# Modulated windowed-attention block followed by a top-2 mixture of eight experts

A Trainium2 kernel in raw Bass, and a series of changes to it. Each change is traced through the code, then its result is given.

The kernel runs eight batches of 256 tokens through modulated normalisation, windowed attention and a residual, then scatters each token's row to its two chosen experts' regions in `routed`. A second phase, `over_slots`, pipelines 40 tiles of 128 rows through the expert matmuls in the stages "x", "h", "t" and "y", and stores the results by rank in `ranked`. Each engine has its own instruction stream, and counting semaphores order the engines and the vector engine's dependent steps (`link`). The eight PSUM banks are shared: `bank[0]` serves attention scores in the batch loop, then slot transposes as `XT_BANK`. The last batch's finishing work (`finish`, `finish_a` to `finish_c`) runs as an `aside` inside the first slot steps, and the slot table is built in an early and a late part.

## The inputs

The reference program's inputs, by name, type and shape:

~~~text
L0_attn_x: float32 [8, 256, 128]
L0_attn_w_qkv: float32 [128, 384]
L0_attn_w_out: float32 [128, 128]
L0_ffn_Wg: float32 [8, 128]
L0_ffn_W1: float32 [8, 352, 128]
L0_ffn_W3: float32 [8, 352, 128]
L0_ffn_W2: float32 [8, 128, 352]
L0_c: float32 [8, 128]
L0_wmod: float32 [128, 768]
~~~

## The kernel

This version passes the check below. Parts that the changes do not touch are left out, as marked.

~~~python
from contextlib import ExitStack
import concourse.bass as bass
from concourse import mybir
F32 = mybir.dt.float32
BF16 = mybir.dt.bfloat16
I32 = mybir.dt.int32
U32 = mybir.dt.uint32
ALU = mybir.AluOpType
ACT = mybir.ActivationFunctionType
AX_X = mybir.AxisListType.X
P = 128
B, S, D = 8, 256, 128
H, W = 16, 64
HD = D // H
E, TOPK, HID = 8, 2, 352
EPS = 1e-5
NT = B * S // P
TOKENS = B * S
REGION = TOKENS + P
N_ROWS = E * REGION + P
N_SLOTS = -(-(TOPK * TOKENS // P + E - 1) // 4) * 4
N_EARLY = ((B - 2) * TOPK * S - E * (P - 1)) // P
N_LATE = N_SLOTS - N_EARLY
PAY = D + 1
HIDP = 384
KT = HIDP // P
WE = 2 * HID + KT * D
LANE = 40
WIN = W + S
OUT_OF_RANGE = 1.0e6
MASKED = -1.0e30
CF = {}
CR = {}
CB = {}
def _columns(table, names):
    at = 0
    for name, n in names:
        table[name] = (at, at + n)
        at += n
    return at
N_CF = _columns(CF, [("ident", P), ("headmask", H), ("iota8", E), ("base8", E), ("tokid", 2 * NT),
                     ("padrow", PAY), ("half", NT)])
N_CR = _columns(CR, [("steps", E * NT), ("tri8", E * E), ("slot", N_LATE * E), ("region", E)])
N_CB = _columns(CB, [("ident", P), ("before", P), ("ones", P), ("region", E), ("mask0", 4 * P), ("mask1", 4 * W)])
def build(nc, x, c_t, wqkv, wout, wmod, wg_t, we, cf, cr, cb, out):
    routed = nc.dram_tensor("routed", [N_ROWS, PAY], F32, kind="Internal").ap()
    ranked = nc.dram_tensor("ranked", [TOPK * TOKENS, D], F32, kind="Internal").ap()
    mod_rows = nc.dram_tensor("mod_rows", [B, 4 * D], F32, kind="Internal").ap()
    with ExitStack() as ctx:
        def sb(name, shape, dt=F32):
            return ctx.enter_context(nc.sbuf_tensor(name, shape, dt))
        def sem(name):
            return ctx.enter_context(nc.semaphore(name))
        bank = [ctx.enter_context(nc.psum_tensor(f"bank{i}", [P, 512], F32)) for i in range(8)]
        S_BANK = bank[0:3]
        PT_BANK = bank[3]
        O_BANK = bank[4]
        M = bank[5:8]
        XT_BANK, H1_BANK, H3_BANK = bank[0], bank[1:3], bank[3:5]
        GT_BANK, Y_BANK = (bank[5], bank[7]), bank[6]
# ... lines 61 to 101 left out
        pay = [sb(f"pay{i}", [P, 2, TOPK, PAY]) for i in range(2)]
        h2_t = sb("h2_t", [P, 2, P])
        sc8 = sb("sc8", [P, 2, E])
        top8 = sb("top8", [P, 2, 8])
        ix8 = sb("ix8", [P, 2, 8], U32)
        top_v = sb("top_v", [P, NT, TOPK])
        hot = sb("hot", [P, 2, TOPK, E])
        hot_b = sb("hot_b", [P, 2, E], BF16)
        hot_2 = sb("hot_2", [P, E], BF16)
        hot_sum = sb("hot_sum", [P, E], BF16)
        junk = sb("junk", [P, 2, TOPK, E])
        row_u = [sb(f"row_u{i}", [P, 2 * TOPK], U32) for i in range(2)]
        ends = sb("ends", [1, E])
        n_e = sb("n_e", [1, E])
        cmp_e = sb("cmp_e", [1, E, NT])
        tiles_e = sb("tiles_e", [1, E])
        cum_m = sb("cum_m", [1, E, E])
        cum_e = sb("cum_e", [1, E])
        taken = sb("taken", [1, 1 + E])
        used = sb("used", [1, E + 1])
        jump = sb("jump", [1, E])
        hop = sb("hop", [1, E])
        ge = sb("ge", [1, N_LATE, E])
        ge_t = sb("ge_t", [1, N_LATE, E])
        slot_e = sb("slot_e", [1, N_LATE])
        slot_t = sb("slot_t", [1, N_LATE])
        table = sb("table", [1, 2 * N_SLOTS + E], I32)
        xt_in = [sb(f"xt_in{i}", [P, PAY]) for i in range(8)]
        ix_u = [sb(f"ix_u{i}", [P, 1], U32) for i in range(4)]
        x_t = [sb(f"x_t{i}", [P, P]) for i in range(2)]
        act1 = [sb(f"act1_{i}", [P, HID]) for i in range(2)]
        gated = [sb(f"gated{i}", [P, HIDP]) for i in range(2)]
        gated_t = [sb(f"gated_t{i}", [P, HIDP]) for i in range(2)]
        y_sb = [sb(f"y_sb{i}", [P, D]) for i in range(4)]
        fin_y = sb("fin_y", [P, NT, TOPK, D])
        fin_b = sb("fin_b", [P, NT, D])
        ex = sb("ex", [P, NT])
        exd = sb("exd", [P, NT])
        w_hi = sb("w_hi", [P, NT])
        w_lo = sb("w_lo", [P, NT])
        def cf_(name, rows=P):
            a, z = CF[name]
            return cf_sb[0:rows, a:z]
        def cr_(name):
            a, z = CR[name]
            return cr_sb[:, a:z]
        def cb_(name):
            a, z = CB[name]
            return cb_sb[:, a:z]
        ident, ident_b, headmask = cf_("ident"), cb_("ident"), cf_("headmask")
        def mod(b, which):
            return mod_bc[:, bass.ds((b * 4 + which) * D, D)]
        def x_tile(t):
            return x_all[:, bass.ds(t, 1), :].rearrange("p a d -> p (a d)")
# ... lines 156 to 204 left out
        h2t_done = sem("h2t_done")
        h2t_copied = sem("h2t_copied")
        gate_done = sem("gate_done")
        sc8_ready = sem("sc8_ready")
        top8_ready = sem("top8_ready")
        ix8_ready = sem("ix8_ready")
        hot1_ready = sem("hot1_ready")
        hot_ready = sem("hot_ready")
        hot2_ready = sem("hot2_ready")
        prefix_done = sem("prefix_done")
        junk_ready = sem("junk_ready")
        rows_ready = sem("rows_ready")
        scattered = [sem(f"scattered{i}") for i in range(2)]
        dve_link = sem("dve_link")
        count_done = sem("count_done")
        count_read = sem("count_read")
        table_ready = sem("table_ready")
        padded = sem("padded")
        xt_loaded = [sem(f"xt_loaded{i}") for i in range(8)]
        xt_done = sem("xt_done")
        xt_copied = sem("xt_copied")
        ix_ready = sem("ix_ready")
        h1_done = sem("h1_done")
        h3_done = sem("h3_done")
        act1_ready = sem("act1_ready")
        gated_ready = sem("gated_ready")
        gt_done = sem("gt_done")
        gt_copied = sem("gt_copied")
        ye_done = sem("ye_done")
        ye_copied = sem("ye_copied")
        y_out = [sem(f"y_out{i}") for i in range(4)]
        fin_in = [sem(f"fin_in{i}") for i in range(4)]
        ex_ready = sem("ex_ready")
        w_ready = sem("w_ready")
        weighted = sem("weighted")
        fin_done = sem("fin_done")
        fin_out = sem("fin_out")
        SCORE_BANK = (0, 1, 2, 0, 1, 2, 0, 1)
        SCORE_AGO = (2, 2, 5, 3, 3, 3, 3, 3)
        block = ctx.enter_context(nc.Block())
        def over_batches(eng, body):
            body(0, 0, 0, True, False)
            with eng.Fori(0, B // 2 - 1) as k:
                body(k * 2 + 1, 1, k, False, False)
                body(k * 2 + 2, 0, k + 1, False, False)
            body(B - 1, 1, B // 2 - 1, False, True)
        def counter(eng, name):
            r = eng.alloc_register(f"{name}_count")
            eng.reg_mov(r, 0)
            return r
        @block.sync
        def _(sp):
            xv = x.rearrange("b (a p) d -> p (b a) d", p=P)
            sp.dma_start(x_all[:, 0:2, :], xv[:, 0:2, :]).then_inc(ld_x0, 16)
            sp.dma_start(ct_sb[:, :], c_t).then_inc(ld_c, 16)
            sp.dma_start(wmod_sb[:, 0:2 * D], wmod[:, 0:2 * D]).then_inc(ld_c, 16)
            sp.dma_start(cf_sb[:, :], cf).then_inc(ld_x0, 16)
            sp.dma_start(wqkv_sb[:, :], wqkv).then_inc(ld_w, 16)
            sp.dma_start(wmod_sb[:, 2 * D:6 * D], wmod[:, 2 * D:6 * D]).then_inc(ld_m, 16)
            sp.dma_start(cb_sb[:, :], cb).then_inc(ld_b, 16)
            sp.dma_start(x_all[:, 2:NT, :], xv[:, 2:NT, :]).then_inc(ld_x, 16)
            sp.dma_start(wout_sb[:, :], wout).then_inc(ld_o, 16)
            sp.dma_start(wg_sb[:, :], wg_t).then_inc(ld_o, 16)
            sp.dma_start(cr_sb[:, :], cr).then_inc(ld_o, 16)
            sp.wait_ge(mod_done, 1)
            sp.dma_start(mod_rows, mod_s[:, :]).then_inc(mod_out, 16)
            sp.wait_ge(mod_out, 16)
            sp.dma_start(mod_bc[:, :], mod_rows.rearrange("b n -> (b n)").partition_broadcast(P)).then_inc(mod_in, 16)
            sp.dma_start(we_sb[:, :], we).then_inc(ld_e, 16)
            def load(s, r):
                if not (isinstance(s, int) and s < 8):
                    sp.wait_ge(xt_done, s - 7)
                    sp.wait_ge(ix_ready, s - 7)
                row = sp.value_load(table[0:1, bass.ds(s, 1)], min_val=0, max_val=N_ROWS - P)
                sp.dma_start(xt_in[r][:, :], routed[bass.ds(row, P), :]).then_inc(xt_loaded[r], 16)
            sp.wait_ge(table_ready, 1)
            for r in scattered:
                sp.wait_ge(r, 16 + 64 * (B // 2 - 1))
            for s in range(N_EARLY):
                load(s, s % 8)
            sp.wait_ge(table_ready, 2)
            for e in range(E):
                row = sp.value_load(table[0:1, 2 * N_SLOTS + e:2 * N_SLOTS + e + 1],
                                    min_val=0, max_val=N_ROWS - P)
                sp.dma_start(routed[bass.ds(row, P), :], cf_("padrow")).then_inc(padded, 16)
            sp.wait_ge(padded, 16 * E)
            for r in scattered:
                sp.wait_ge(r, 16 + 64 * (B // 2))
            with sp.Fori(N_EARLY // 8, N_SLOTS // 8) as k:
                for r in range(8):
                    load(k * 8 + r, r)
            for r in range(4):
                sp.wait_ge(y_out[r], 16 * (N_SLOTS // 4))
            rv = ranked.rearrange("(t p k) d -> p t (k d)", k=TOPK, p=P)
            n = NT // 4
            for i in range(4):
                sp.dma_start(fin_y[:, n * i:n * i + n, :, :].rearrange("p t k d -> p t (k d)"),
                             rv[:, n * i:n * i + n, :]).then_inc(fin_in[i], 16)
            ov = out.rearrange("b (a p) d -> p (b a) d", p=P)
            for i in range(4):
                sp.wait_ge(fin_done, i + 1)
                sp.dma_start(ov[:, n * i:n * i + n, :], fin_b[:, n * i:n * i + n, :]).then_inc(fin_out, 16)
            sp.wait_ge(fin_out, 64)
        STAGES = (("x", 2), ("h", 1), ("t", 0), ("y", -1))
        STRAIGHT = (N_SLOTS - 3) % 8 + 8
        def over_slots(eng, step, aside=None, before_loop=None):
            aside = aside or (lambda i, at: None)
            def at_end(s):
                step(s, s % 8, [c for c, d in STAGES if 0 <= s + d < N_SLOTS], lambda at: aside(s + 2, at))
            for s in range(-2, STRAIGHT):
                at_end(s)
            if before_loop:
                before_loop()
            with eng.Fori(0, (N_SLOTS - 3 - STRAIGHT) // 8) as k:
                for r in range(8):
                    step(k * 8 + (STRAIGHT + r), (STRAIGHT + r) % 8, [c for c, _ in STAGES], lambda at: None)
            for s in range(N_SLOTS - 3, N_SLOTS + 1):
                at_end(s)
        def after(s, n):
            return not isinstance(s, int) or s >= n
        @block.tensor
        def _(pe):
# ... lines 327 to 329 left out
            mm(M[1][:, 0:B], wmod_sb[:, D:2 * D], silu_c[:, :], start=True, stop=True)
            mm(M[1][:, B:2 * B], wmod_sb[:, 0:D], silu_c[:, :], start=True, stop=True).then_inc(mod_t_mm, 1)
            def norm_t(b):
                pe.wait_ge(normed_ready, b + 1)
                pe.transpose(M[2][:, 0:P], normed[:, 0, :], ident)
                pe.transpose(M[2][:, P:2 * P], normed[:, 1, :], ident).then_inc(nt_done, 1)
            def project_qk(b):
                pe.wait_ge(ht_ready, b + 1)
                mm(M[2][:, 0:S], wqkv_sb[:, 0:D], h_t[:, W:WIN], start=True, stop=True)
                mm(M[2][:, S:2 * S], wqkv_sb[:, D:2 * D], h_t[:, W:WIN], start=True, stop=True).then_inc(qk_done, 1)
            def project_v():
                for c in range(4):
                    last = mm(M[0][:, c * P:(c + 1) * P], h_t[:, c * W:c * W + 2 * W], wqkv_sb[:, 2 * D:3 * D],
                              start=True, stop=True)
                last.then_inc(v_done, 1)
            def scores(b, par, i):
# ... lines 346 to 350 left out
                if 0 < i < 4 and (after(b, 1) or i == 1):
                    pe.wait_ge(kdiag_pool, b * 3 - 2 + quad if after(b, 1) else 1)
                elif i in (2, 3):
                    pe.wait_ge(kdiag_dve, i - 1)
# ... lines 355 to 391 left out
            def rden_t(e, m):
                pe.wait_ge(rden_ready, e + 1)
                for p in range(2):
                    last = pe.transpose(m[:, p * P:(p + 1) * P],
                                        rden_w[:, p * H:(p + 1) * H, :].rearrange("p h d -> p (h d)"), ident)
                last.then_inc(rt_done, 1)
            def out_project(e, m):
                pe.wait_ge(on_ready, e + 1)
                pe.wait_ge(woutg_ready, e + 1)
                for p in range(2):
                    last = mm(m[:, p * D:(p + 1) * D], o_n[:, p, :], wout_g[:, :], start=True, stop=True)
                last.then_inc(y_done, 1)
            def h2_transpose(e, par, m):
                pe.wait_ge(h2_ready, e + 1)
                for p in range(2):
                    last = pe.transpose(m[:, p * P:(p + 1) * P], pay[par][:, p, 0, 0:D], ident)
                last.then_inc(h2t_done, 1)
            def gate(e, m):
                pe.wait_ge(h2t_copied, e + 1)
                for p in range(2):
                    last = mm(m[:, p * E:(p + 1) * E], h2_t[:, p, :], wg_sb[:, :], start=True, stop=True,
                              skip_group_check=True)
                last.then_inc(gate_done, 1)
            def prefix(e, m):
# ... lines 416 to 422 left out
                last.then_inc(prefix_done, 1)
            def finish(e, par, i, areas):
                if i == 0:
                    rden_t(e, areas[0])
                if i == 1:
                    out_project(e, areas[1])
                if i == 4:
                    h2_transpose(e, par, areas[0])
                if i == 5:
                    gate(e, areas[1])
                if i == 7:
                    prefix(e, areas[1])
            def spare(b, par, i, first, last):
                if i == 0:
                    if not first:
                        pe.wait_ge(v_copied, b + 1)
                    if last:
                        pe.wait_ge(rows_ready, B - 2)
                        mm(M[2][:, 0:E], cb_("ones"), hot_sum[:, :], start=True, stop=True).then_inc(count_done, 1)
                if not first:
                    finish(b - 1, 1 - par, i, M)
# ... lines 444 to 470 left out
            pe.wait_ge(ld_m, 16)
            mm(PT_BANK[0:B, :], silu_c[:, :], wmod_sb[:, 2 * D:6 * D], start=True, stop=True).then_inc(mod_mm, 1)
            scores(0, 0, 1)
            pe.wait_ge(mod_done, 1)
# ... lines 475 to 479 left out
            w_at = [pe.alloc_register(f"w_at{q}") for q in range(4)]
            def weights(q, at, n):
                w = pe.snap(w_at[q], min_val=0, max_val=(E - 1) * WE)
                return we_sb[:, bass.ds(w + at, n)]
            def step(s, r, stages, aside):
                if "h" in stages:
                    n = (r + 1) % 2
                    pe.wait_ge(xt_copied, s + 2)
                    if after(s, 1):
                        pe.wait_ge(gated_ready, s)
                    mm(H1_BANK[n][:, 0:HID], x_t[n][:, :], weights((r + 1) % 4, 0, HID), start=True,
                       stop=True).then_inc(h1_done, 1)
                    mm(H3_BANK[n][:, 0:HID], x_t[n][:, :], weights((r + 1) % 4, HID, HID), start=True,
                       stop=True).then_inc(h3_done, 1)
                if "x" in stages:
                    q = (r + 2) % 8
                    pe.reg_load(w_at[q % 4], table[0:1, bass.ds(s + (2 + N_SLOTS), 1)])
                    pe.wait_ge(xt_loaded[q], (s + 2 - q) * 2 + 16)
                    if after(s, -1):
                        pe.wait_ge(xt_copied, s + 2)
                    aside("before x")
                    pe.transpose(XT_BANK[:, 0:P], xt_in[q][:, 0:D], ident).then_inc(xt_done, 1)
                if "t" in stages:
                    pe.wait_ge(gated_ready, s + 1)
                    if after(s, 2):
                        pe.wait_ge(gt_copied, s - 1)
                    for k in range(KT):
                        last = pe.transpose(GT_BANK[r % 2][:, k * P:(k + 1) * P],
                                            gated[r % 2][:, k * P:(k + 1) * P], ident)
                    last.then_inc(gt_done, 1)
                if "y" in stages:
                    n = (r - 1) % 2
                    pe.wait_ge(gt_copied, s)
                    if after(s, 2):
                        pe.wait_ge(ye_copied, s - 1)
                    for k in range(KT):
                        last = mm(Y_BANK[:, 0:D], gated_t[n][:, k * P:(k + 1) * P],
                                  weights((r - 1) % 4, 2 * HID + k * D, D), start=(k == 0), stop=(k == KT - 1))
                    last.then_inc(ye_done, 1)
                aside("end")
            ASIDE_READ = {0: on_ready, 1: x2_ready, 4: h2t_copied, 5: sc8_ready, 7: rows_ready}
            def aside(i, at):
                if at == "before x" and i - 1 in ASIDE_READ:
                    pe.wait_ge(ASIDE_READ[i - 1], B)
                if at == "before x" and i == 9:
                    pe.wait_ge(count_read, 2)
                if at == "end":
                    if i in ASIDE_READ or i == 8:
                        pe.wait_ge(xt_copied, i + 1)
                    finish(B - 1, 1, i, (XT_BANK, XT_BANK))
                    if i == 8:
                        mm(XT_BANK[:, 0:E], cb_("ones"), hot_sum[:, :], start=True, stop=True).then_inc(count_done, 1)
            over_slots(pe, step, aside, lambda: pe.wait_ge(table_ready, 2))
        @block.scalar
        def _(act):
            act.wait_ge(ld_c, 32)
            act.activation(silu_c[:, :], ct_sb[:, :], ACT.Silu).then_inc(silu_done, 1)
            act.activation(warm[:, :], ct_sb[:, 0:1], ACT.Exp)
            def modulate(b):
                act.wait_ge(nt_done, b + 1)
                act.activation(h_t[:, W:WIN], M[2][:, 0:S], ACT.Identity, bias=mod_t[:, bass.ds(b + B, 1)],
                               scale=mod_t[:, bass.ds(b, 1)]).then_inc(ht_ready, 1)
            def copy_qk(b, par):
                act.wait_ge(qk_done, b + 1)
                act.activation(q_t[par][:, :], M[2][:, 0:S], ACT.Copy, scale=float(HD) ** -0.5)
                if after(b, 1):
                    act.wait_ge(kdiag_pool, b * 3 - 2)
                if not after(b, 2) and after(b, 1):
                    act.wait_ge(kdiag_dve, 2)
                act.copy(k_sb[:, :], M[2][:, S:2 * S]).then_inc(qk_copied, 1)
# ... lines 550 to 573 left out
            def copy_pay(e, par):
                act.wait_ge(h2_ready, e + 1)
                act.copy(pay[par][:, :, 1, 0:D], pay[par][:, :, 0, 0:D]).then_inc(pay_ready, 1)
            def copy_h2t(e, area):
                act.wait_ge(h2t_done, e + 1)
                act.copy(h2_t[:, :, :].rearrange("p a d -> p (a d)"), area[:, 0:2 * P]).then_inc(h2t_copied, 1)
            def batch(b, par, half, first, last):
                for i in range(8):
# ... lines 582 to 604 left out
            over_batches(act, batch)
            def step(s, r, stages, aside):
                if "h" in stages:
                    n = (r + 1) % 2
# ... lines 609 to 612 left out
                if "x" in stages:
                    act.wait_ge(xt_done, s + 3)
                    if after(s, 0):
                        act.wait_ge(h3_done, s + 1)
                    act.copy(x_t[r % 2][:, :], XT_BANK[:, 0:P]).then_inc(xt_copied, 1)
                if "y" in stages:
                    q = (r - 1) % 4
                    act.wait_ge(ye_done, s)
                    if after(s, 5):
                        act.wait_ge(y_out[q], (s - 1 - q) * 4)
                    act.copy(y_sb[q][:, :], Y_BANK[:, 0:D]).then_inc(ye_copied, 1)
                aside("a")
            def aside(i, at):
                if i == 4:
                    copy_pay(B - 1, 1)
                    copy_h2t(B - 1, XT_BANK)
            def exp_difference():
                act.wait_ge(ex_ready, 1)
                act.activation(ex[:, :], exd[:, :], ACT.Exp).then_inc(ex_ready, 1)
            over_slots(act, step, aside, exp_difference)
            n = NT // 4
            act.wait_ge(w_ready, 1)
            for i in range(4):
                act.wait_ge(fin_in[i], 16)
                for t in range(n * i, n * i + n):
                    last = act.activation(fin_b[:, t, :], fin_y[:, t, 1, :], ACT.Copy, scale=w_lo[:, t:t + 1])
                last.then_inc(weighted, 1)
        @block.vector
        def _(dve):
            links = counter(dve, "links")
            def link(ins, on_its_own=False):
                ins.then_inc(dve_link, 1)
                dve.reg_add(links, links, 1)
                if on_its_own:
                    dve.wait_ge(ld_x0, 32)
                dve.wait_ge(dve_link, links)
# ... lines 649 to 681 left out
            def neg_max(b, i):
                dve.wait_ge(scores_done, b * 8 + i + 1)
                dve.tensor_reduce(negmax[:, i % 4, :], S_BANK[SCORE_BANK[i]][:, :].rearrange("p (h k) -> p h k", h=4),
                                  AX_X, ALU.max, negate=True).then_inc(negmax_done, 1)
            def copy_probs_t(g, i):
                dve.wait_ge(pt_done, g + 1)
                if after(g, 2):
                    dve.wait_ge(pv_done, g - 1)
                dve.tensor_copy(probs_t[i % 2][:, :, :].rearrange("p h q -> p (h q)"), PT_BANK[:, :]).then_inc(pt_copied, 1)
            finish = counter(dve, "finish")
            def wait_alone(sem_):
                dve.wait_ge(ld_x0, 32)
                dve.wait_ge(sem_, finish)
            def copy_output(b, p):
                dve.wait_ge(pv_done, b * 8 + 4 * p + 4)
                dve.tensor_copy(o_sb[:, p, :], O_BANK[:, 0:P]).then_inc(o_copied, 1)
            def invert_sums(par):
                dve.reciprocal(rden[:, :], den[par][:, :]).then_inc(sums_inverted, 1)
            def widen_sums():
                dve.wait_ge(sums_inverted, finish)
                dve.tensor_copy(rden_w[:, :, :], rden[:, :].unsqueeze(2).to_broadcast([P, 2 * H, HD])).then_inc(rden_ready, 1)
            def divide_output(e, area):
                dve.wait_ge(rt_done, finish)
                dve.wait_ge(o_copied, e * 2 + 2)
                dve.tensor_tensor(o_n[:, :, :].rearrange("p a d -> p (a d)"), area[:, 0:2 * P],
                                  o_sb[:, :, :].rearrange("p a d -> p (a d)"), ALU.mult).then_inc(on_ready, 1)
            def add_residual(e, area):
                dve.wait_ge(y_done, finish)
                x2 = x_all[:, bass.ds(e * 2, 2), :]
                dve.tensor_tensor(x2, area[:, 0:2 * D].rearrange("p (a d) -> p a d", a=2), x2,
                                  ALU.add).then_inc(x2_ready, 1)
            def stats_2(e):
                wait_alone(x2_ready)
                for p in range(2):
                    last = dve.bn_stats(stats2[:, p, :], x_tile(e * 2 + p))
                last.then_inc(stats2_ready, 1)
            def aggregate_2():
                wait_alone(stats2_ready)
                for p in range(2):
                    last = dve.bn_aggr(mv2[:, p, :], stats2[:, p, :])
                last.then_inc(mv2_ready, 1)
            def variance_2():
                dve.wait_ge(mv2_ready, finish)
                dve.tensor_scalar(veps2[:, :], mv2[:, :, 1], EPS, None, ALU.add).then_inc(var2_ready, 1)
            def centre_2(e):
                for p in range(2):
                    last = dve.scalar_tensor_tensor(out=centred[:, p, :], in0=x_tile(e * 2 + p), scalar=mv2[:, p, 0:1],
                                                    in1=mod(e, 1), op0=ALU.subtract, op1=ALU.mult)
                last.then_inc(centred_ready, 1)
            def modulate_2(e, par, half):
                dve.wait_ge(scattered[par], half * 64 + 16)
                dve.tensor_copy(pay[par][:, :, :, D],
                                cf_("tokid")[:, bass.ds(e * 4, 4)].rearrange("p (a k) -> p a k", a=2))
                dve.wait_ge(rstd2_ready, finish)
                dve.wait_ge(centred_ready, finish)
                for p in range(2):
                    last = dve.scalar_tensor_tensor(out=pay[par][:, p, 0, 0:D], in0=centred[:, p, :],
                                                    scalar=rstd2[:, p:p + 1], in1=mod(e, 2), op0=ALU.mult,
                                                    op1=ALU.add)
                last.then_inc(h2_ready, 1)
            def copy_scores(area):
                dve.wait_ge(gate_done, finish)
                dve.tensor_copy(sc8[:, :, :].rearrange("p a e -> p (a e)"), area[:, 0:2 * E]).then_inc(sc8_ready, 1)
            def top_scores():
                wait_alone(sc8_ready)
                for p in range(2):
                    last = dve.max(top8[:, p, :], sc8[:, p, :])
                last.then_inc(top8_ready, 1)
# ... lines 750 to 755 left out
            def one_hot():
                dve.wait_ge(ix8_ready, finish)
                for p in range(2):
                    last = dve.tensor_tensor(hot[:, p, :, :], ix8[:, p, 0:TOPK].unsqueeze(2).to_broadcast([P, TOPK, E]),
                                             cf_("iota8").unsqueeze(1).to_broadcast([P, TOPK, E]), ALU.is_equal)
                last.then_inc(hot1_ready, 1)
            def sum_ranks():
                dve.wait_ge(hot1_ready, finish)
                dve.tensor_tensor(hot_b[:, :, :], hot[:, :, 0, :], hot[:, :, 1, :], ALU.add).then_inc(hot_ready, 1)
            def sum_tiles():
                dve.wait_ge(hot_ready, finish)
                dve.tensor_tensor(hot_2[:, :], hot_b[:, 0, :], hot_b[:, 1, :], ALU.add).then_inc(hot2_ready, 1)
            def choose_rows(par, area):
                dve.wait_ge(prefix_done, finish)
                for p in range(2):
                    last = dve.tensor_tensor(junk[:, p, :, :], hot[:, p, :, :],
                                             area[:, p * E:(p + 1) * E].unsqueeze(1).to_broadcast([P, TOPK, E]), ALU.mult)
                last.then_inc(junk_ready, 1)
                dve.wait_ge(hot2_ready, finish)
                dve.tensor_tensor(hot_sum[:, :], hot_sum[:, :], hot_2[:, :], ALU.add)
                dve.wait_ge(junk_ready, finish)
                with nc.allow_low_precision(reason="one term of a sum is not zero, and whole"):
                    dve.tensor_reduce(row_u[par][:, :], junk[:, :, :, :].rearrange("p a k e -> p (a k) e"), AX_X,
                                      ALU.add).then_inc(rows_ready, 1)
            def finish_a(i, e, areas):
                if i == 0:
                    dve.reg_add(finish, finish, 1)
                    widen_sums()
                if i == 1:
                    divide_output(e, areas[0])
                if i == 2:
                    add_residual(e, areas[1])
                if i == 3:
                    variance_2()
                if i == 6:
                    top_scores()
                if i == 7:
                    sum_ranks()
            def finish_b(i, e):
                if i == 2:
                    stats_2(e)
                if i == 3:
                    centre_2(e)
                if i == 6:
                    top_experts(e)
                if i == 7:
                    sum_tiles()
            def finish_c(i, e, par, half, areas):
                if i == 0:
                    copy_output(e, 1)
                if i == 2:
                    aggregate_2()
                if i == 3:
                    modulate_2(e, par, half)
                if i == 5:
                    copy_scores(areas[1])
                if i == 6:
                    one_hot()
                if i == 7:
                    choose_rows(par, areas[1])
            def read_counts(area, n):
                dve.wait_ge(count_done, n)
                dve.tensor_copy(ends[:, :], area[0:1, 0:E]).then_inc(count_read, 1)
            def table_tiles(early):
                dve.wait_ge(count_read, 1 if early else 2)
                link(dve.scalar_tensor_tensor(out=n_e[:, :], in0=ends[:, :], scalar=float(P - 1) if early else 0.0,
                                              in1=cf_("base8", 1), op0=ALU.subtract, op1=ALU.subtract))
                if not early:
                    dve.tensor_copy(table[:, 2 * N_SLOTS:2 * N_SLOTS + E], ends[:, :])
                link(dve.tensor_tensor(cmp_e[:, :, :], n_e[:, :].unsqueeze(2).to_broadcast([1, E, NT]),
                                       cr_("steps").rearrange("p (e j) -> p e j", e=E), ALU.is_gt))
                link(dve.tensor_reduce(tiles_e[:, :], cmp_e[:, :, :], AX_X, ALU.add))
                if not early:
                    link(dve.tensor_tensor(tiles_e[:, :], tiles_e[:, :], used[:, 0:E], ALU.subtract))
            def table_sums(early):
                link(dve.tensor_tensor(cum_m[:, :, :], cr_("tri8").rearrange("p (e f) -> p e f", e=E),
                                       tiles_e[:, :].unsqueeze(1).to_broadcast([1, E, E]), ALU.mult))
                dve.tensor_tensor(jump[:, :], cr_("region") if early else hop[:, :], tiles_e[:, :], ALU.subtract)
                link(dve.tensor_reduce(cum_e[:, :], cum_m[:, :, :], AX_X, ALU.add))
            def table_passed(n):
                slots = cr_("slot").rearrange("p (s e) -> p s e", e=E)[:, 0:n, :]
                link(dve.tensor_tensor(ge[:, 0:n, :], slots, cum_e[:, :].unsqueeze(1).to_broadcast([1, n, E]), ALU.is_ge))
                dve.tensor_reduce(slot_e[:, 0:n], ge[:, 0:n, :], AX_X, ALU.add)
                link(dve.tensor_tensor(ge_t[:, 0:n, :], ge[:, 0:n, :], jump[:, :].unsqueeze(1).to_broadcast([1, n, E]),
                                       ALU.mult))
            def table_rows(n, first):
                link(dve.tensor_reduce(slot_t[:, 0:n], ge_t[:, 0:n, :], AX_X, ALU.add))
                dve.tensor_scalar(slot_e[:, 0:n], slot_e[:, 0:n], float(E - 1), None, ALU.min)
                slots = cr_("slot").rearrange("p (s e) -> p s e", e=E)[:, 0:n, 0]
                link(dve.scalar_tensor_tensor(out=slot_t[:, 0:n], in0=slot_t[:, 0:n], scalar=used[:, 0:1], in1=slots,
                                              op0=ALU.add, op1=ALU.add))
                dve.tensor_scalar(table[:, N_SLOTS + first:N_SLOTS + first + n], slot_e[:, 0:n], float(WE), None, ALU.mult)
                dve.tensor_scalar(table[:, first:first + n], slot_t[:, 0:n], float(E * REGION // P), float(P),
                                  ALU.min, ALU.mult).then_inc(table_ready, 1)
            def table_used():
                link(dve.tensor_scalar(taken[:, 1:], cum_e[:, :], float(N_EARLY), None, ALU.min))
                link(dve.tensor_tensor(used[:, 0:E], taken[:, 1:], taken[:, 0:E], ALU.subtract))
                link(dve.tensor_tensor(hop[:, :], used[:, 1:], used[:, 0:E], ALU.subtract))
                link(dve.tensor_tensor(hop[:, :], hop[:, :], cr_("region"), ALU.add))
            def batch(b, par, half, first, last):
                e, epar = b - 1, 1 - par
                ehalf = half if par else half - 1
                for i in range(8):
# ... lines 859 to 861 left out
                    if i == 0 and not last:
                        dve.wait_ge(rstd_ready, 2 if first else 3)
                        dve.wait_ge(nt_done, b + 1)
                        norm(b + 1)
# ... lines 866 to 871 left out
                    elif not last:
                        neg_max(b + 1, i + 2 - 8)
                    if first and 1 <= i < 7:
                        done = norm_stats(2 + 2 * i, 2)
                        if i == 6:
                            done.then_inc(var_ready, 1)
                    if i == 4:
                        copy_output(b, 0)
                    if not first:
                        finish_c(i, e, epar, ehalf, M)
                    if last:
                        if i == 1:
                            read_counts(M[2], 1)
                            table_tiles(True)
                        if i == 2:
                            table_sums(True)
                        if i == 3:
                            table_passed(N_EARLY)
                        if i == 4:
                            table_rows(N_EARLY, 0)
                        if i == 6:
                            table_used()
                if first:
                    dve.wait_ge(mod_in, 16)
            neg_max(0, 0)
            dve.wait_ge(mod_mm, 1)
            gates = PT_BANK[0:B, :].rearrange("b (k d) -> b k d", k=4)[:, 0:4:3, :]
            mod_g = mod_s[:, :].rearrange("b (k d) -> b k d", k=4)[:, 0:4:3, :]
            dve.tensor_scalar(mod_s[:, D:2 * D], PT_BANK[0:B, 2 * D:3 * D], 1.0, None, ALU.add)
            link(dve.tensor_scalar(mod_a[:, :, :], gates, -1.0, None, ALU.mult))
            dve.tensor_copy(mod_s[:, 2 * D:3 * D], PT_BANK[0:B, D:2 * D])
            link(dve.tensor_tensor(mod_b[:, :, :], mod_a[:, :, :], gates, ALU.max))
            dve.tensor_scalar(mod_b[:, :, :], mod_b[:, :, :], 0.25, None, ALU.max)
            link(dve.tensor_scalar(mod_a[:, :, :], gates, 0.0, 2.0, ALU.is_ge, ALU.mult))
            dve.scalar_tensor_tensor(out=mod_g, in0=mod_a[:, :, :], scalar=-1.0, in1=mod_b[:, :, :], op0=ALU.add,
                                     op1=ALU.mult).then_inc(mod_done, 1)
            neg_max(0, 1)
            dve.wait_ge(ld_b, 16)
            dve.tensor_copy(hot_sum[:, :], cb_("region"))
            dve.memset(taken[:, 0:1], 0.0)
            dve.memset(used[:, :], 0.0)
            dve.wait_ge(ld_o, 48)
            over_batches(dve, batch)
            def difference():
                dve.tensor_tensor(exd[:, :], top_v[:, :, 1], top_v[:, :, 0], ALU.subtract).then_inc(ex_ready, 1)
            def rank_weights():
                dve.wait_ge(ex_ready, 2)
                link(dve.tensor_scalar(exd[:, :], ex[:, :], 1.0, None, ALU.add))
                link(dve.reciprocal(w_hi[:, :], exd[:, :]))
                dve.tensor_tensor(w_lo[:, :], ex[:, :], w_hi[:, :], ALU.mult).then_inc(w_ready, 1)
            def aside(i, at):
                areas = (XT_BANK, XT_BANK)
                if at == "a":
                    finish_a(i, B - 1, areas)
                    if i == 9:
                        read_counts(XT_BANK, 2)
                if at == "b":
                    finish_b(i, B - 1)
                if at == "c":
                    finish_c(i, B - 1, 1, (B - 1) // 2, areas)
                    if i == 9:
                        table_tiles(False)
                    if i == 10:
                        table_sums(False)
                        table_passed(N_LATE)
                    if i == 11:
                        table_rows(N_LATE, N_EARLY)
                        difference()
            def step(s, r, stages, aside):
                aside("a")
                if "h" in stages:
                    n = (r + 1) % 2
                    dve.wait_ge(h3_done, s + 2)
                    dve.wait_ge(act1_ready, s + 2)
                    if after(s, 1):
                        dve.wait_ge(gt_done, s)
                    dve.tensor_tensor(gated[n][:, 0:HID], H3_BANK[n][:, 0:HID], act1[n][:, :],
                                      ALU.mult).then_inc(gated_ready, 1)
                aside("b")
                if "h" in stages:
                    q, x = (r + 1) % 4, (r + 1) % 8
                    dve.wait_ge(xt_loaded[x], (s + 1 - x) * 2 + 16)
                    if after(s, 3):
                        dve.wait_ge(y_out[q], (s + 1 - q) * 4)
                    dve.tensor_copy(ix_u[q][:, :], xt_in[x][:, D:D + 1]).then_inc(ix_ready, 1)
                if "t" in stages:
                    dve.wait_ge(gt_done, s + 1)
# ... lines 959 to 978 left out
        def _(pool):
# ... lines 980 to 983 left out
            def inv_std(count, t, n):
                pool.wait_ge(var_ready, count)
                pool.tensor_tensor(rstd[:, t:t + n], veps[:, t:t + n], cf_("half")[:, 0:n], ALU.pow).then_inc(rstd_ready, 1)
            def inv_std2(e):
                pool.wait_ge(var2_ready, e + 1)
                pool.tensor_tensor(rstd2[:, :], veps2[:, :], cf_("half")[:, 0:2], ALU.pow).then_inc(rstd2_ready, 1)
            def gate_wout(b):
                if after(b, 1):
                    pool.wait_ge(y_done, b)
                pool.tensor_tensor(wout_g[:, :], wout_sb[:, :], mod(b, 0), ALU.mult).then_inc(woutg_ready, 1)
# ... lines 994 to 1000 left out
            def scatter(par):
                pool.reg_add(batches, batches, 1)
                pool.wait_ge(ld_x0, 32)
                pool.wait_ge(rows_ready, batches)
                pool.wait_ge(pay_ready, batches)
                for p in range(2):
                    for k in range(TOPK):
                        at = bass.IndirectOffsetOnAxis(ap=row_u[par][:, 2 * p + k:2 * p + k + 1], axis=0)
                        pool.indirect_dma_start(routed[:, :], at, pay[par][:, p, k, :], None).then_inc(scattered[par], 16)
            def batch(b, par, half, first, last):
                if not first:
# ... lines 1012 to 1031 left out
            def store(s, q):
# ... lines 1033 to 1036 left out
                pool.indirect_dma_start(ranked[:, :], bass.IndirectOffsetOnAxis(ap=ix_u[q][:, 0:1], axis=0),
                                        y_sb[q][:, :], None, bounds_check=TOPK * TOKENS - 1,
                                        oob_is_err=False).then_inc(y_out[q], 16)
            for q in range(4):
                store(q, q)
# ... lines 1042 to 1045 left out
def constants():
# ... lines 1047 to 1059 left out
    put("steps", np.tile(np.arange(NT) * P, E))
# ... lines 1061 to 1067 left out
    put("region", np.tile(np.arange(E) * (REGION // P), (P, 1)))
# ... lines 1069 to 1076 left out
def kernel(L0_attn_x, L0_attn_w_qkv, L0_attn_w_out, L0_ffn_Wg, L0_ffn_W1, L0_ffn_W3, L0_ffn_W2, L0_c, L0_wmod):
# ... lines 1078 to 1092 left out
    args = {k: nc.dram_tensor(k, w.shape, mybir.dt.from_np(w.dtype), kind="ExternalInput").ap()
            for k, w in arrays.items()}
    out = nc.dram_tensor("out", [B, S, D], F32, kind="ExternalOutput").ap()
# ... lines 1096 to 1099 left out
~~~

## The check

Each version is built for the chip and then run in the instruction-level simulator with its race detector on. The run must end, and the outputs must be finite and agree with the reference within bounds. A version can fail by a data race (a PSUM bank conflict among them), a semaphore race, a deadlock, NaN or inf, wrong values, a read of memory that it has not written, or a refusal by the build. The simulator fills memory that was never written with NaN and refuses most reads of bytes that still belong to an earlier tile.

## Change 1, to the kernel above

~~~diff
--- before.py
+++ after.py
@@ -111,7 +111,6 @@
         hot_sum = sb("hot_sum", [P, E], BF16)
         junk = sb("junk", [P, 2, TOPK, E])
         row_u = [sb(f"row_u{i}", [P, 2 * TOPK], U32) for i in range(2)]
-        ends = sb("ends", [1, E])
         n_e = sb("n_e", [1, E])
         cmp_e = sb("cmp_e", [1, E, NT])
         tiles_e = sb("tiles_e", [1, E])
@@ -217,7 +216,6 @@
         scattered = [sem(f"scattered{i}") for i in range(2)]
         dve_link = sem("dve_link")
         count_done = sem("count_done")
-        count_read = sem("count_read")
         table_ready = sem("table_ready")
         padded = sem("padded")
         xt_loaded = [sem(f"xt_loaded{i}") for i in range(8)]
@@ -497,7 +495,6 @@
                     pe.wait_ge(xt_loaded[q], (s + 2 - q) * 2 + 16)
                     if after(s, -1):
                         pe.wait_ge(xt_copied, s + 2)
-                    aside("before x")
                     pe.transpose(XT_BANK[:, 0:P], xt_in[q][:, 0:D], ident).then_inc(xt_done, 1)
                 if "t" in stages:
                     pe.wait_ge(gated_ready, s + 1)
@@ -516,19 +513,13 @@
                         last = mm(Y_BANK[:, 0:D], gated_t[n][:, k * P:(k + 1) * P],
                                   weights((r - 1) % 4, 2 * HID + k * D, D), start=(k == 0), stop=(k == KT - 1))
                     last.then_inc(ye_done, 1)
-                aside("end")
-            ASIDE_READ = {0: on_ready, 1: x2_ready, 4: h2t_copied, 5: sc8_ready, 7: rows_ready}
+                aside("a")
             def aside(i, at):
-                if at == "before x" and i - 1 in ASIDE_READ:
-                    pe.wait_ge(ASIDE_READ[i - 1], B)
-                if at == "before x" and i == 9:
-                    pe.wait_ge(count_read, 2)
-                if at == "end":
-                    if i in ASIDE_READ or i == 8:
-                        pe.wait_ge(xt_copied, i + 1)
-                    finish(B - 1, 1, i, (XT_BANK, XT_BANK))
-                    if i == 8:
-                        mm(XT_BANK[:, 0:E], cb_("ones"), hot_sum[:, :], start=True, stop=True).then_inc(count_done, 1)
+                finish(B - 1, 1, i, (XT_BANK[:, P:3 * P], Y_BANK[:, P:3 * P]))
+                if i == 8:
+                    pe.wait_ge(rows_ready, B)
+                    mm(XT_BANK[:, P:P + E], cb_("ones"), hot_sum[:, :], start=True, stop=True,
+                       skip_group_check=True).then_inc(count_done, 1)
             over_slots(pe, step, aside, lambda: pe.wait_ge(table_ready, 2))
         @block.scalar
         def _(act):
@@ -625,7 +616,7 @@
             def aside(i, at):
                 if i == 4:
                     copy_pay(B - 1, 1)
-                    copy_h2t(B - 1, XT_BANK)
+                    copy_h2t(B - 1, XT_BANK[:, P:3 * P])
             def exp_difference():
                 act.wait_ge(ex_ready, 1)
                 act.activation(ex[:, :], exd[:, :], ACT.Exp).then_inc(ex_ready, 1)
@@ -813,15 +804,12 @@
                     one_hot()
                 if i == 7:
                     choose_rows(par, areas[1])
-            def read_counts(area, n):
-                dve.wait_ge(count_done, n)
-                dve.tensor_copy(ends[:, :], area[0:1, 0:E]).then_inc(count_read, 1)
-            def table_tiles(early):
-                dve.wait_ge(count_read, 1 if early else 2)
-                link(dve.scalar_tensor_tensor(out=n_e[:, :], in0=ends[:, :], scalar=float(P - 1) if early else 0.0,
+            def table_tiles(area, early):
+                dve.wait_ge(count_done, 1 if early else 2)
+                link(dve.scalar_tensor_tensor(out=n_e[:, :], in0=area[0:1, 0:E], scalar=float(P - 1) if early else 0.0,
                                               in1=cf_("base8", 1), op0=ALU.subtract, op1=ALU.subtract))
                 if not early:
-                    dve.tensor_copy(table[:, 2 * N_SLOTS:2 * N_SLOTS + E], ends[:, :])
+                    dve.tensor_copy(table[:, 2 * N_SLOTS:2 * N_SLOTS + E], area[0:1, 0:E])
                 link(dve.tensor_tensor(cmp_e[:, :, :], n_e[:, :].unsqueeze(2).to_broadcast([1, E, NT]),
                                        cr_("steps").rearrange("p (e j) -> p e j", e=E), ALU.is_gt))
                 link(dve.tensor_reduce(tiles_e[:, :], cmp_e[:, :, :], AX_X, ALU.add))
@@ -881,8 +869,7 @@
                         finish_c(i, e, epar, ehalf, M)
                     if last:
                         if i == 1:
-                            read_counts(M[2], 1)
-                            table_tiles(True)
+                            table_tiles(M[2], True)
                         if i == 2:
                             table_sums(True)
                         if i == 3:
@@ -920,17 +907,15 @@
                 link(dve.reciprocal(w_hi[:, :], exd[:, :]))
                 dve.tensor_tensor(w_lo[:, :], ex[:, :], w_hi[:, :], ALU.mult).then_inc(w_ready, 1)
             def aside(i, at):
-                areas = (XT_BANK, XT_BANK)
+                areas = (XT_BANK[:, P:3 * P], Y_BANK[:, P:3 * P])
                 if at == "a":
                     finish_a(i, B - 1, areas)
-                    if i == 9:
-                        read_counts(XT_BANK, 2)
                 if at == "b":
                     finish_b(i, B - 1)
                 if at == "c":
                     finish_c(i, B - 1, 1, (B - 1) // 2, areas)
                     if i == 9:
-                        table_tiles(False)
+                        table_tiles(areas[0], False)
                     if i == 10:
                         table_sums(False)
                         table_passed(N_LATE)
~~~

The change moves the last batch's finishing results to columns of `XT_BANK` and `Y_BANK` beside the slot results, drops the tensor engine's waits around them, and lets `table_tiles` read the counts directly from PSUM. Two things are to be checked: whether different engines' accesses to `XT_BANK` and `Y_BANK` stay ordered, and whether both count reads in `table_tiles` finish before those columns are overwritten.

In the tensor engine's `step` at `s = -2` only stage "x" runs: slot 0 is transposed into `XT_BANK[:, 0:P]`, raising `xt_done` to 1. The scalar engine then reads that bank in `act.copy(x_t[r % 2][:, :], XT_BANK[:, 0:P])` and raises `xt_copied`. The tensor engine goes on to `aside("a")` with `i = 0`, where `rden_t` waits for `rden_ready` at 8 and writes columns 128 to 383 of bank 0. `rden_ready` comes from the vector engine's `widen_sums`, which waits for `sums_inverted`; neither covers the scalar copy.

That write and that read are unordered. Disjoint columns do not separate them: the Trainium skill's PSUM page says two engines in one bank and quadrant collide whichever bytes they touch, so a chip is harmed too.

The early counts in `M[2]` are read under `link`, before the vector engine raises the `gated_ready` that releases `GT_BANK[1]`. The late reads share bank 0 with the transpose at `s = 7`, which waits for `xt_loaded` and for `xt_copied` at 9, neither of which covers those reads: a second unordered pair, nine steps later.

Verdict: it fails with a data race.

Result: the version failed with a data race.

~~~text
PsumBankConflict: PSUM bank conflict (core 0): PE WRITE(bank0) and the earlier Activation READ(bank0) both use PSUM bank 0, partitions 0-31, and nothing orders them: the earlier instruction is Activation instruction #337 and engine PE is only synchronized with Activation instructions through #336. Two engines may not access one 2048-byte PSUM bank within the same 32-partition quadrant at the same time, reads included and whether or not their bytes overlap (here partitions 0-127 on Activation and 0-127 on PE): the bank is one single-ported RAM per partition and the hardware does not arbitrate. On trn2 the NEFF runs to completion and NRT reports TRAINIUM_NC_ERROR_TYPE_PSUM_COLLISION (NRT_EXEC_COMPLETED_WITH_ERR, code 1004), a colliding read can return corrupted data and a colliding Activation or DVE write is mostly dropped; measured for every pairing of a PE write, an Activation read or write and a DVE read or write in one block, clean across quadrants and across banks. Order the two with a semaphore wait, or put them on different banks. (neuron-cc's scheduler fences such pairs, in a pass concourse does not run; Tile serializes the accesses to each PSUM bank.)
[cut]
~~~

## Change 2, to the kernel above

~~~diff
--- before.py
+++ after.py
@@ -625,7 +625,7 @@
             def aside(i, at):
                 if i == 4:
                     copy_pay(B - 1, 1)
-                    copy_h2t(B - 1, XT_BANK)
+                    copy_h2t(B - 1, XT_BANK[:, P:3 * P])
             def exp_difference():
                 act.wait_ge(ex_ready, 1)
                 act.activation(ex[:, :], exd[:, :], ACT.Exp).then_inc(ex_ready, 1)
~~~

The change makes the scalar engine's `copy_h2t` for the last batch read from `XT_BANK[:, P:3 * P]` in place of the start of `XT_BANK`. Two things are to be checked: whether the columns that `copy_h2t` reads are those that `h2_transpose` fills for that batch, and whether `h2t_done` and `h2t_copied` order that read against every tensor-engine write of those columns.

The tensor engine still calls `finish(B - 1, 1, i, (XT_BANK, XT_BANK))`, so at `i = 4` `h2_transpose` has `m = XT_BANK` and fills columns 0 to 127 with token tile 0 and 128 to 255 with tile 1. `copy_h2t` copies `area[:, 0:2 * P]`, which is now columns 128 to 383 of the bank. `h2_t[:, 0, :]` therefore receives tile 1, and `h2_t[:, 1, :]` receives columns that `h2_transpose` does not write. Bank 0 is also `S_BANK[0]`, all 512 columns of which `neg_max` reduces, so those columns hold old attention scores: written and finite.

The copy waits for `h2t_done` at 8, raised by the second transpose. Before the next transpose into `XT_BANK`, `aside("before x")` with `i = 5` waits for `h2t_copied` at 8. The order holds, with neither a race nor a deadlock.

The values do not hold. `gate` multiplies this wrong `h2_t` by `wg_sb`, `copy_scores` passes the products on, and the 256 tokens of batch 7 are routed by scores that are not theirs. The output is finite and wrong there.

Verdict: it gives wrong values.

Result: the version gave wrong values.

~~~text
output 0 (8, 256, 128): relative error 4.757e-02 (under 2e-2 is asked for); farthest at (7, 206, 104): 0.8304327726364136 for 1.6762034893035889
~~~

## Change 3, to the kernel above

~~~diff
--- before.py
+++ after.py
@@ -497,7 +497,6 @@
                     pe.wait_ge(xt_loaded[q], (s + 2 - q) * 2 + 16)
                     if after(s, -1):
                         pe.wait_ge(xt_copied, s + 2)
-                    aside("before x")
                     pe.transpose(XT_BANK[:, 0:P], xt_in[q][:, 0:D], ident).then_inc(xt_done, 1)
                 if "t" in stages:
                     pe.wait_ge(gated_ready, s + 1)
~~~

The change removes the call `aside("before x")` that precedes the tensor engine's transpose into `XT_BANK[:, 0:P]` in `step`. Two things are to be checked: whether each result of `finish` in `XT_BANK` is read before that transpose overwrites it, and whether `read_counts` has copied the second counts out of `XT_BANK` before the transpose that follows them.

At `s = -2` the tensor engine's `aside("end")` runs `rden_t`, which fills columns 0 to 255 of `XT_BANK` and raises `rt_done` to 8. Their reader is the vector engine's `divide_output` at its step `s = -1`, which takes `area[:, 0:2 * P]` after `rt_done` at 8 and `o_copied` at 16, then raises `on_ready`. The tensor engine's step `s = -1` does stage "h" for slot 0, then stage "x" for slot 1, which waits for `xt_loaded` and for `xt_copied` at 1. That count was already reached before `rden_t` began, and no wait in this stage names `on_ready`.

So the transpose of slot 1 into `XT_BANK[:, 0:P]` and the read in `divide_output` are unordered. They share bank 0 and columns 0 to 127: the read can collide, or find slot data where the reciprocals stood.

The counts are exposed in the same way. The matmul at `i = 8` follows a wait for `xt_copied` at 9, and the transpose at `s = 7` waits for that same 9, so nothing holds it until `read_counts` has finished. That pair comes eight steps later.

Verdict: it fails with a data race.

Result: the version failed with a data race.

~~~text
PsumBankConflict: PSUM bank conflict (core 0): DVE READ(bank0) and the earlier PE WRITE(bank0) both use PSUM bank 0, partitions 0-31, and nothing orders them: the earlier instruction is PE instruction #1125 and engine DVE is only synchronized with PE instructions through #1122. Two engines may not access one 2048-byte PSUM bank within the same 32-partition quadrant at the same time, reads included and whether or not their bytes overlap (here partitions 0-127 on PE and 0-127 on DVE): the bank is one single-ported RAM per partition and the hardware does not arbitrate. On trn2 the NEFF runs to completion and NRT reports TRAINIUM_NC_ERROR_TYPE_PSUM_COLLISION (NRT_EXEC_COMPLETED_WITH_ERR, code 1004), a colliding read can return corrupted data and a colliding Activation or DVE write is mostly dropped; measured for every pairing of a PE write, an Activation read or write and a DVE read or write in one block, clean across quadrants and across banks. Order the two with a semaphore wait, or put them on different banks. (neuron-cc's scheduler fences such pairs, in a pass concourse does not run; Tile serializes the accesses to each PSUM bank.)
[cut]
~~~

## Change 4, to the kernel above

~~~diff
--- before.py
+++ after.py
@@ -920,11 +920,9 @@
                 link(dve.reciprocal(w_hi[:, :], exd[:, :]))
                 dve.tensor_tensor(w_lo[:, :], ex[:, :], w_hi[:, :], ALU.mult).then_inc(w_ready, 1)
             def aside(i, at):
-                areas = (XT_BANK, XT_BANK)
+                areas = (XT_BANK[:, P:3 * P], Y_BANK[:, P:3 * P])
                 if at == "a":
                     finish_a(i, B - 1, areas)
-                    if i == 9:
-                        read_counts(XT_BANK, 2)
                 if at == "b":
                     finish_b(i, B - 1)
                 if at == "c":
~~~

The change points the vector engine's last-batch `areas` at columns `P:3 * P` of `XT_BANK` and `Y_BANK`, and removes the second call of `read_counts`. Two things are to be checked: whether `areas` names the columns that the tensor engine's `finish` writes for that batch, and whether `count_read` reaches the value for which `table_tiles` and the tensor engine wait.

The tensor engine still passes `(XT_BANK, XT_BANK)` to `finish`, so `rden_t` and `out_project` each fill columns 0 to 255 of bank 0. At `i = 1` `divide_output` now reads columns 128 to 383 of that bank. The values are the wrong ones, but all are written, because bank 0 is `S_BANK[0]` and `neg_max` reduces its 512 columns.

At `i = 2` `add_residual` waits for `y_done` at 8 and reads `area[:, 0:2 * D]`, now columns 128 to 383 of `Y_BANK`, which is bank 6. As `M[1]` that bank took 0 to 15 from the modulation matmuls, 0 to 255 from `out_project`, 0 to 15 from `gate` and the result of `prefix`, which `choose_rows` reads at 0 to 15; the slot products `Y_BANK[:, 0:D]` begin only at `s = 1`. These writes end at column 255. The read runs on to 383, into memory that was never written, and is refused.

The semaphore is a second fault. `read_counts(M[2], 1)` brings `count_read` to 1, while `table_tiles(False)` and the tensor engine wait for 2 at `i = 9`. The tensor engine would stop there, seven steps after the refused read.

Verdict: it reads memory that it has not written, or goes out of bounds.

Result: the version read memory that it had not written, or went out of bounds.

~~~text
RuntimeError: Attempt to read data for psum tensor bank6 (id: 7) accessed memory that's partially uninitialized
~~~

## Change 5, to the kernel above

~~~diff
--- before.py
+++ after.py
@@ -889,7 +889,7 @@
                             table_passed(N_EARLY)
                         if i == 4:
                             table_rows(N_EARLY, 0)
-                        if i == 6:
+                        if i == 5:
                             table_used()
                 if first:
                     dve.wait_ge(mod_in, 16)
~~~

The change calls `table_used` at part 5 of the last batch's loop on the vector engine, where it was called at part 6. Two things are to be checked: whether the read of `used[:, 0:1]` in `table_rows` is complete before `table_used` writes `used`, and whether `cum_e` and `taken[:, 0:1]` hold their final values when `table_used` reads them.

`table_rows(N_EARLY, 0)` at part 4 reads `used[:, 0:1]` as the scalar of a `scalar_tensor_tensor` wrapped in `link`. `link` raises `dve_link`, adds 1 to `links` and waits for that total, so this read has finished before the next vector instruction is issued. The unlinked instructions after it read `slot_e` and `slot_t` and write `table`. `table_used` writes `taken`, `used` and `hop`, so it overlaps none of them. `hop` has no earlier reader, since `table_sums(True)` uses `cr_("region")`.

`cum_e` is written by a linked `tensor_reduce` in `table_sums(True)` at part 2. `table_passed` at part 3 only reads it, and its next write is in `table_sums(False)`, in the slot phase. `taken[:, 0:1]` is set by `memset` before `over_batches`, and the only part of `taken` that `table_used` writes is `taken[:, 1:]`. Nine linked instructions of the table calls at parts 1 to 4 lie between that `memset` and part 5, on a queue that is strict FIFO.

Inside `table_used` all four instructions are linked, so each result is complete before the next one reads it. Without `on_its_own`, `link` waits only for the vector engine's own increments, so the earlier call waits on no other engine.

Verdict: it passes the check.

Result: the version passed the check.
